# A change to a kernel

A Trainium2 kernel in raw Bass. Each change is traced through the code before it is run; then its result is given, and at the end why.

## The inputs

From the reference program:

~~~python
kernel_name = 'mk_metaformer_d1_conv_nchw128_8407f7'
_drawn_inputs = setup_inputs
def setup_inputs(seed: int = 0):
    np.random.seed(seed)
    _w = jnp.asarray
    def _rec_inputs():
        import jax
        import jax.numpy as jnp
        _gk = jax.random.key(seed)
        x = -8.268e-05 + 0.9999 * jax.random.normal(jax.random.fold_in(_gk, 1), (32, 128, 112, 112), jnp.float32)
        return x
    x = _rec_inputs()
    def _L0_conv_setup():
        import jax, jax.numpy as jnp
        import numpy as np
        from jax import lax
        STRIDE = (1, 1)
        PAD = ((1, 1), (1, 1))
        def ste_sign(x, alpha):
            q = jnp.sign(x)
            e = jnp.tanh(alpha * x)
            return lax.stop_gradient(q - e) + e
        def dwconv(x, w, channels):
            return lax.conv_general_dilated(x, w, window_strides=STRIDE, padding=PAD, dimension_numbers=('NCHW', 'OIHW', 'NCHW'), feature_group_count=channels)
        key = jax.random.key(seed)
        k1, k2 = jax.random.split(key)
        x = jax.random.normal(k1, (32, 128, 112, 112), dtype=jnp.float32)
        weight = jax.random.normal(k2, (128, 1, 3, 3), dtype=jnp.float32)
        alpha_x = jnp.ones((), dtype=jnp.float32)
        alpha_w = jnp.ones((), dtype=jnp.float32)
        return {'x': x, 'weight': weight, 'alpha_x': alpha_x, 'alpha_w': alpha_w}
    _L0_conv_all = _L0_conv_setup()
    _L0_conv_in = {k: v for k, v in _L0_conv_all.items() if k in ('weight', 'alpha_x', 'alpha_w', )}
    del _L0_conv_all
    def _L0_ffn_setup():
        import jax, jax.numpy as jnp
        import numpy as np
        BN_EPS = 1e-05
        key = jax.random.key(seed)
        k1, k2, k3 = jax.random.split(key, 3)
        B, T, I, H = (64, 2048, 128, 128)
        x = jax.random.normal(k1, (B, T, I), dtype=jnp.float32)
        W = jax.random.normal(k2, (H, I), dtype=jnp.float32) * (1.0 / np.sqrt(I))
        V = jnp.linalg.qr(jax.random.normal(k3, (H, H), dtype=jnp.float32))[0]
        gamma = jnp.ones((H,), dtype=jnp.float32)
        beta = jnp.zeros((H,), dtype=jnp.float32)
        return {'x': x, 'W': W, 'V': V, 'gamma': gamma, 'beta': beta}
    _L0_ffn_all = _L0_ffn_setup()
    _L0_ffn_in = {k: v for k, v in _L0_ffn_all.items() if k in ('W', 'V', 'gamma', 'beta', )}
    del _L0_ffn_all
    return {
        "x": x,
        "L0_conv_weight": _L0_conv_in["weight"],
        "L0_conv_alpha_x": _L0_conv_in["alpha_x"],
        "L0_conv_alpha_w": _L0_conv_in["alpha_w"],
        "L0_ffn_W": _L0_ffn_in["W"],
        "L0_ffn_V": _L0_ffn_in["V"],
        "L0_ffn_gamma": _L0_ffn_in["gamma"],
        "L0_ffn_beta": _L0_ffn_in["beta"],
    }
def setup_inputs(seed=0):
    import zlib
    import numpy as np
    out = dict(_drawn_inputs(seed))
    spreads = {'L0_ffn_gamma': (1.0, 0.6), 'L0_ffn_beta': (0.0, 2.0)}
    factors = {'L0_ffn_V': 2.853}
    for name, (base, spread) in spreads.items():
        noise = np.random.default_rng([zlib.crc32(name.encode()), seed]).standard_normal(out[name].shape)
        drawn = base * np.exp(spread * noise) if base else spread * noise
        out[name] = jnp.asarray(drawn.astype(out[name].dtype))
    for name, factor in factors.items():
        out[name] = (out[name] * factor).astype(out[name].dtype)
    return out
~~~

## The kernel

This version passes the check below. Parts that the changes do not touch are left out, as marked.

~~~python
from contextlib import ExitStack
import concourse.bass as bass
from concourse import mybir
F32 = mybir.dt.float32
F32R = mybir.dt.float32r
BF16 = mybir.dt.bfloat16
I32 = mybir.dt.int32
ACT = mybir.ActivationFunctionType
ALU = mybir.AluOpType
AX = mybir.AxisListType
NB, CH, HT, WD = 32, 128, 112, 112
TAPS = 3
CL, WR = 8, 16
# ... lines 14 to 27 stand in the diff
        return
    eng.wait_ge(sem, count)
def conv_phase(nc, x, weight, x2, stat2):
    with ExitStack() as ctx:
        def sb(name, shape, dt=F32):
            return ctx.enter_context(nc.sbuf_tensor(name, shape, dt))
        def ps(name, shape, dt=F32):
            return ctx.enter_context(nc.psum_tensor(name, shape, dt))
        def sem(name):
            return ctx.enter_context(nc.semaphore(name))
        X = sb("X", [128, XBUFS, CC, TN])
# ... lines 39 to 72 stand in the diff
        var1_eps = sem("var1_eps")
        xn_ready, hi_ready, sg_ready, lo_ready = sem("xn_ready"), sem("hi_ready"), sem("sg_ready"), sem("lo_ready")
        conv_done, d_ready, d_added = sem("conv_done"), sem("d_ready"), sem("d_added")
        sq2_ready, sq2_added, x2_ready = sem("sq2_ready"), sem("sq2_added"), sem("x2_ready")
        stat2_summed, stat2_ready, stat2_stored = sem("stat2_summed"), sem("stat2_ready"), sem("stat2_stored")
        block = ctx.enter_context(nc.Block())
        LOAD = 16 * CL * BG
        x_rows = x.rearrange("b (cl cc) h w -> b cl h cc w", cc=CC)
# ... lines 81 to 86 stand in the diff
                top, bottom = isinstance(q, int) and q == 0, isinstance(q, int) and q == BANDS - 1
                lo, hi = (1 if top else 0), (WR - 1 if bottom else WR)
                for cl in range(CL):
                    for b in range(BG):
                        dst = X[cl * WR + lo:cl * WR + hi, buf].rearrange("p c (b w) -> p c b w", b=BG)[:, :, b]
                        src = x_rows[bass.ds(g * BG + b, 1), cl]
                        sp.dma_start(dst, src[0, bass.ds(BR * q - 1 + lo, hi - lo)]).then_inc(x_loaded, 16)
            def store_tile(q, g, buf):
                for cl in range(CL):
                    for b in range(BG):
                        src = X[cl * WR + 1:cl * WR + 1 + BR, buf].rearrange("p c (b w) -> p c b w", b=BG)[:, :, b]
                        sp.dma_start(x2_rows[cl, bass.ds(q, 1), bass.ds(g * BG + b, 1)][0, 0], src).then_inc(x2_stored, 16)
            def store_stats(q, g):
                for s in range(2):
                    src = stat_out[1:1 + BR, s].rearrange("p (b w) -> p b w", b=BG)
                    sp.dma_start(stat2_rows[s, bass.ds(q, 1)][0, :, bass.ds(g * BG, BG)], src).then_inc(stat2_stored, 16)
            sp.wait_ge(x_cleared, 3)
            for cl in range(CL):
# ... lines 105 to 150 stand in the diff
                pool.wait_ge(masks_ready, step)
                nc.gpsimd.affine_select(out=diag[:, dy], in_=diag[:, dy], compare_op=ALU.not_equal, fill=1.0,
                                        base=1 - dy, pattern=[[-1, 128]], channel_multiplier=1).then_inc(masks_ready, 1)
                step += 1
                for base, cm, pat in ((0, 1, [[-WR, CL], [0, WR]]), (WR - 1, -1, [[WR, CL], [0, WR]])):
                    pool.wait_ge(masks_ready, step)
                    nc.gpsimd.affine_select(out=diag[:, dy].rearrange("p (c r) -> p c r", r=WR),
                                            in_=diag[:, dy].rearrange("p (c r) -> p c r", r=WR),
                                            compare_op=ALU.is_ge, fill=0.0, base=base, pattern=pat,
                                            channel_multiplier=cm).then_inc(masks_ready, 1)
                    step += 1
                for ro in (0, WR - 1):
                    pool.wait_ge(masks_ready, step)
                    nc.gpsimd.memset(diag[:, dy].rearrange("p (c r) -> p c r", r=WR)[:, :, ro], 0.0).then_inc(masks_ready, 1)
                    step += 1
            nc.gpsimd.memset(same_row[:, :], 0.0).then_inc(masks_ready, 1)
            nc.gpsimd.memset(row_mask[:, :], 1.0).then_inc(masks_ready, 1)
            nc.gpsimd.memset(eps1[:, :], LN1_EPS).then_inc(masks_ready, 1)
            step += 3
            for k in range(1 - CL, CL):
                pool.wait_ge(masks_ready, step)
                nc.gpsimd.affine_select(out=same_row[:, :], in_=same_row[:, :], compare_op=ALU.not_equal, fill=1.0 / CH,
                                        base=k * WR, pattern=[[-1, 128]], channel_multiplier=1).then_inc(masks_ready, 1)
                step += 1
            for cl in range(CL):
                for q, r in ((0, 0), (BANDS - 1, WR - 1)):
                    pool.wait_ge(masks_ready, step)
                    nc.gpsimd.affine_select(out=row_mask[:, q:q + 1], in_=row_mask[:, q:q + 1], compare_op=ALU.not_equal,
                                            fill=0.0, base=-(cl * WR + r), pattern=[[0, 1]],
                                            channel_multiplier=1).then_inc(masks_ready, 1)
                    step += 1
            pool.wait_ge(masks_ready, step)
# ... lines 183 to 230 stand in the diff
            nc.scalar.activation(band_sg[:, :, :, :].rearrange("p c d m -> p (c d m)"),
# ... lines 232 to 308 stand in the diff
            for cc in range(CC):
                for dx in range(TAPS):
                    for dy in range(TAPS):
                        w1 = wcol[:, cc, dy * TAPS + dx:dy * TAPS + dx + 1]
                        if dy == 0:
                            i = nc.vector.tensor_scalar(full[:, cc, dx], diag[:, dy], w1, None, ALU.mult)
                        else:
                            dve.wait_ge(rstd_step, n)
                            i = nc.vector.scalar_tensor_tensor(full[:, cc, dx], diag[:, dy], w1, full[:, cc, dx],
                                                               ALU.mult, ALU.add)
                        i.then_inc(rstd_step, 1)
                        n += 1
            base = n
            dve.wait_ge(rstd_step, base)
            nc.vector.tensor_copy(band_hi[:, :, :, :].rearrange("p c d m -> p (c d m)"),
                                  full.rearrange("p c d m -> p (c d m)")).then_inc(full_ready, 1)
            dve.wait_ge(full_ready, 1)
            nc.vector.tensor_tensor(band_lo[:, :, :, :].rearrange("p c d m -> p (c d m)"),
                                    full.rearrange("p c d m -> p (c d m)"),
# ... lines 328 to 366 stand in the diff
                else:
# ... lines 368 to 468 stand in the diff
            tile(0, False, True, True)
            with pe.Fori(1, TILES - 2) as t:
                tile(pe.snap(t), True, True, True)
            tile(TILES - 2, True, True, False)
            tile(TILES - 1, True, False, False)
            sum_stats2(TILES - 1)
STEPS = 8
BLOCKS = WD // STEPS
QUAD = 4
IMG_GROUPS = 2
IMGS = NB // IMG_GROUPS
COLS = IMGS * BANDS
PARTS = 3
HALF = BLOCKS // 2
WINDOW_BUFS = 3
TOLERANCE = 2.0 ** -22
def rstd_phase(nc, stat2, rparts):
    with ExitStack() as ctx:
        def sb(name, shape, dt=F32):
            return ctx.enter_context(nc.sbuf_tensor(name, shape, dt))
        def sem(name):
            return ctx.enter_context(nc.semaphore(name))
        moments = sb("moments", [COLS, 2, IMG_GROUPS, BR, WD])
        rstd = sb("rstd", [COLS, IMG_GROUPS, BR, WD])
        work = sb("work", [COLS, IMG_GROUPS, BR, WD])
        ident = sb("ident_r", [128, 128])
        left = sb("left", [WD, BR * IMG_GROUPS, COLS])
        part = [sb(f"part{i}", [WD, BR * IMG_GROUPS, COLS], BF16) for i in range(PARTS)]
        per_bank = 512 // COLS
        banks = BR * IMG_GROUPS // per_bank
        turned = ctx.enter_context(nc.psum_tensor("turned", [WD, banks, per_bank, COLS], F32))
        loaded, ident_ready, squared, var_ready, seeded = (sem(n) for n in ("loaded", "ident_ready", "squared", "var_ready", "seeded"))
        step, rstd_ready, turned_ready, left_ready, parts_stored = (sem(n) for n in ("step", "rstd_done", "turned_ready", "left_ready", "parts_stored"))
        part_ready = sem("part_ready")
        block = ctx.enter_context(nc.Block())
        flat = lambda t: t.rearrange("p g r w -> p (g r w)")
        @block.sync
        def _(sp):
            src = stat2.rearrange("s r (g b) q w -> s g (b q) r w", g=IMG_GROUPS)
            for s in range(2):
                for g in range(IMG_GROUPS):
                    sp.dma_start(moments[:, s, g], src[s, g]).then_inc(loaded, 16)
            dst = rparts.rearrange("r g p j s c -> p (j s) (r g) c")
            for i in range(PARTS):
                sp.wait_ge(part_ready, 1 + i)
                sp.dma_start(dst[i], part[i][:, :, :]).then_inc(parts_stored, 16)
            sp.wait_ge(parts_stored, 16 * PARTS)
        @block.gpsimd
        def _(pool):
            nc.gpsimd.memset(ident[:, :], 0.0).then_inc(ident_ready, 1)
            pool.wait_ge(ident_ready, 1)
            nc.gpsimd.affine_select(out=ident[:, :], in_=ident[:, :], compare_op=ALU.not_equal, fill=1.0, base=0,
                                    pattern=[[-1, 128]], channel_multiplier=1).then_inc(ident_ready, 1)
        @block.scalar
        def _(act):
            act.wait_ge(loaded, 16 * 4)
            nc.scalar.activation(flat(work[:, :, :, :]), flat(moments[:, 0]), ACT.Square).then_inc(squared, 1)
# ... lines 526 to 571 left out
    for part in range(PARTS):
# ... lines 573 to 576 left out
def statistics_phase(nc, x2, rparts, W, V, gamma, beta, wT, vT, bias_q):
    with ExitStack() as ctx:
        def sb(name, shape, dt=F32):
            return ctx.enter_context(nc.sbuf_tensor(name, shape, dt))
        def sem(name):
            return ctx.enter_context(nc.semaphore(name))
        quads = WD // QUAD
        total = BR * IMG_GROUPS * quads
        X = sb("X_stat", [128, IMG_GROUPS, COLS, WD])
# ... lines 586 to 646 left out
        def _(dve):
# ... lines 648 to 656 left out
            def body(row, g, j, first):
                for i in range(2):
# ... lines 659 to 663 left out
                    src = X[:, g, :, bass.ds(j * STEPS + i * QUAD, QUAD)].rearrange("p c s -> p s c")
# ... lines 665 to 717 left out
def scan_phase(nc, x2, rparts, wT, vT, bias_q, out):
    with ExitStack() as ctx:
        def sb(name, shape, dt=F32):
            return ctx.enter_context(nc.sbuf_tensor(name, shape, dt))
        def sem(name):
            return ctx.enter_context(nc.semaphore(name))
        X = sb("X_scan", [128, WINDOW_BUFS, COLS, WD])
        R = sb("R_scan", [128, WINDOW_BUFS, BLOCKS, COLS], BF16)
        T = sb("T_scan", [128, IMG_GROUPS, 2, QUAD, COLS])
        Y = sb("Y", [128, IMG_GROUPS, STEPS, COLS])
# ... lines 728 to 757 left out
        def run_bodies(eng, u, parity, groups, then, body, before_last=None):
            def place(u, parity, g, b):
                window = (u + 1 - g) // 2
                return (IMG_GROUPS * window + g) % WINDOW_BUFS, (parity + 1 - g) % 2 * HALF + b
# ... lines 762 to 796 left out
        def one_by_one_sync(sp):
            src = x2.rearrange("c r b q w -> r q c b w")
            dst = out.rearrange("b c (q r) w -> q r c b w", r=BR)
            def row(n, q, r):
                before, through = sp.snap(n * 16 + 16), sp.snap((n + 1) * BLOCKS + 1)
# ... lines 802 to 821 left out
        def one_by_one_vector(dve):
            nc.vector.memset(y_seq[:, STEPS - 1], 0.0).then_inc(q_y, 1)
            nc.vector.memset(small[:, 3:4], 0.0).then_inc(q_added, 1)
            def body(m, n, q, j):
                part = x_row[:, :, bass.ds(j * STEPS, STEPS)]
# ... lines 827 to 850 left out
        def _(sp):
            sp.wait_ge(pick_ready, 1)
            for g in both:
                src, half = x2_win[BR - 1, g], WD // 2
# ... lines 855 to 860 left out
            def window_through(w, g, refill):
                held = (lambda v: v) if isinstance(w, int) else sp.snap
                buf = held((IMG_GROUPS * w + g) % WINDOW_BUFS)
# ... lines 864 to 866 left out
                if not isinstance(w, int) or w > 0:
                    for b in range(IMGS):
                        src = X[:, bass.ds(buf, 1), b * BANDS:(b + 1) * BANDS][:, 0]
# ... lines 870 to 923 left out
        def _(dve):
            def scale(g, m_next, place, i):
                buf, j = place
                wait(dve, spread_done[g], 2 * m_next + i + 1)
                src = X[:, buf, :, bass.ds(j * STEPS + i * QUAD, QUAD)].rearrange("p c s -> p s c")
                nc.vector.tensor_tensor(T[:, g, i], src, RB[:, g, i], ALU.mult).then_inc(scaled[g], 1)
            def add_states(g, m, place, i):
                buf, j = place
                wait(dve, y_ready[g], m * STEPS + (i + 1) * QUAD)
                part = X[:, buf, :, bass.ds(j * STEPS + i * QUAD, QUAD)]
# ... lines 934 to 941 left out
            def unit(u, parity, groups, then):
                run_bodies(dve, u, parity, groups, then, body, lambda: wait_window(dve, u, parity, then))
                if isinstance(u, int) and u < IMG_GROUPS:
                    last = Y[:, u, STEPS - 1]
# ... lines 946 to 974 left out
        def _(pe):
            def spread(g, place, i, half):
                buf, j = place
# ... lines 978 to 1016 left out
def build(nc, x, conv_weight, W, V, gamma, beta, out):
    x2 = nc.dram_tensor("x2", (CH, BR, NB, BANDS, WD), F32, kind="Internal").ap()
    stat2 = nc.dram_tensor("stat2", (2, BR, NB, BANDS, WD), F32, kind="Internal").ap()
# ... lines 1020 to 1024 left out
        bias = ctx.enter_context(nc.sbuf_tensor("bias", [128, 1], F32))
# ... lines 1026 to 1046 left out
~~~

## The check

Each version is built for the chip and then run in the instruction-level simulator with its race detector on. The run must end, and the outputs must be finite and agree with the reference within bounds. A version can fail by a data race, a semaphore race, a deadlock, NaN or inf, wrong values, a read of memory that it has not written, or a refusal by the build. The simulator fills memory that was never written with NaN and refuses most reads of bytes that still belong to an earlier tile.

## Change 1, to the kernel above

~~~diff
--- before.py
+++ after.py
@@ -14,14 +14,17 @@
 CC = CH // CL
 BR = WR - 2
 BANDS = HT // BR
-BG = 4
+BG = 2
 GROUPS = NB // BG
 TILES = BANDS * GROUPS
 TN = BG * WD
-PAIRS = CC // 2
+SC = 4
+SLOTS = CC // SC
+BC = 2
+BANKS = SC // BC
 PITCH = WD + 2
-LEAD = 1
-XBUFS = 3
+LEAD = 2
+XBUFS = 6
 LN1_EPS, LN2_EPS, BN_EPS = 1e-6, 1e-5, 1e-5
 def wait(eng, sem, count):
     if isinstance(count, int) and count <= 0:
@@ -39,34 +42,35 @@
         band_hi = sb("band_hi", [128, CC, TAPS, 128], F32R)
         band_lo = sb("band_lo", [128, CC, TAPS, 128], F32R)
         band_sg = sb("band_sg", [128, CC, TAPS, 128], F32R)
-        xn = sb("xn", [128, 2, 2, TN])
-        xn_hi = sb("xn_hi", [128, 2, 2, BG, PITCH], F32R)
-        xn_lo = sb("xn_lo", [128, 2, 2, BG, PITCH], F32R)
-        xn_sg = sb("xn_sg", [128, 2, 2, BG, PITCH], F32R)
-        acc_sq1 = sb("acc_sq1", [128, 2, TN])
-        acc_sq2 = sb("acc_sq2", [128, 2, TN])
-        acc_d = sb("acc_d", [128, 2, TN])
+        xn = sb("xn", [128, 2, SC, TN])
+        xn_hi = sb("xn_hi", [128, 2, SC, BG, PITCH], F32R)
+        xn_lo = sb("xn_lo", [128, 2, SC, BG, PITCH], F32R)
+        xn_sg = sb("xn_sg", [128, 2, SC, BG, PITCH], F32R)
+        acc_sq1 = sb("acc_sq1", [128, SC, TN])
+        acc_sq2 = sb("acc_sq2", [128, SC, TN])
+        acc_d = sb("acc_d", [128, SC, TN])
         mean1 = sb("mean1", [128, XBUFS, TN])
-        rstd1 = sb("rstd1", [128, TN])
+        rstd1 = sb("rstd1", [128, 2, TN])
         newton = sb("newton", [128, TN])
         stat_out = sb("stat_out", [WR, 2, TN])
         same_row = sb("same_row", [128, 128])
         masks = sb("masks", [128, BANDS + 1])
         row_mask = masks[:, 0:BANDS]
         eps1 = masks[:, BANDS:BANDS + 1]
-        conv = ps("conv", [128, 2, 512])
-        sq = ps("sq", [128, 2, 512])
-        sq2b = ps("sq2b", [128, 2, 512])
-        stats = ps("stats", [128, 2, 512])
-        full = X[:, 2].rearrange("p c n -> p (c n)")[:, 0:CC * TAPS * 128].rearrange(
-            "p (c d m) -> p c d m", c=CC, d=TAPS)
-        diag = X[:, 1].rearrange("p c n -> p (c n)")[:, 0:TAPS * 128].rearrange("p (d m) -> p d m", m=128)
-        wcol = X[:, 1].rearrange("p c n -> p (c n)")[:, TAPS * 128:TAPS * 128 + CC * TAPS * TAPS].rearrange(
-            "p (c k) -> p c k", c=CC)
+        conv = ps("conv", [128, BANKS, 512])
+        sq = ps("sq", [128, BANKS, 512])
+        sq2b = ps("sq2b", [128, BANKS, 512])
+        stats = ps("stats", [128, 2, 2, 256])
+        mean_sum, var_sum, stats2_sum = stats[:, 0, 0, 0:TN], stats[:, 1, 0, 0:TN], stats[:, :, 1, 0:TN]
+        spare = X[:, 2:XBUFS].rearrange("p x c n -> p (x c n)")
+        diag = spare[:, 0:TAPS * 128].rearrange("p (d m) -> p d m", m=128)
+        wcol = spare[:, TAPS * 128:TAPS * 128 + CC * TAPS * TAPS].rearrange("p (c k) -> p c k", c=CC)
+        full_at = CC * TN
+        full = spare[:, full_at:full_at + CC * TAPS * 128].rearrange("p (c d m) -> p c d m", c=CC, d=TAPS)
         x_loaded, x2_stored = sem("x_loaded"), sem("x2_stored")
         w_loaded, masks_ready, full_ready = sem("w_loaded"), sem("masks_ready"), sem("full_ready")
         band_ready, pads_zero = sem("band_ready"), sem("pads_zero")
-        x_cleared = sem("x_cleared")
+        x_cleared, tile_in = sem("x_cleared"), sem("tile_in")
         mean1_summed, mean1_ready = sem("mean1_summed"), sem("mean1_ready")
         centered, sq1_ready, sq1_added = sem("centered"), sem("sq1_ready"), sem("sq1_added")
         var1_summed, seed_ready, rstd_step, rstd_ready = sem("var1_summed"), sem("seed_ready"), sem("rstd_step"), sem("rstd_ready")
@@ -81,6 +85,19 @@
         x2_rows = x2.rearrange("(cl cc) r b q w -> cl q b r cc w", cc=CC)
         stat2_rows = stat2.rearrange("s r b q w -> s q r b w")
         flat = lambda t: t.rearrange("p a b -> p (a b)")
+        def lead_of(t, k, has_next, has_next2):
+            s = k + LEAD
+            if s < SLOTS:
+                return (t + 1, s) if has_next else None
+            return (t + 2, s - SLOTS) if has_next2 else None
+        def before(t, k, by, has_prev):
+            if k >= by:
+                return t, k - by
+            return (t - 1, SLOTS + k - by) if has_prev else None
+        def following(t, k, has_next):
+            if k + 1 < SLOTS:
+                return t, k + 1
+            return (t + 1, 0) if has_next else None
         @block.sync
         def _(sp):
             def load_tile(q, g, buf):
@@ -105,46 +122,54 @@
                 src = weight[cl * CC:(cl + 1) * CC].rearrange("c o i j -> o (c i j)")
                 sp.dma_start(wcol[cl * WR:(cl + 1) * WR].rearrange("p c k -> p (c k)"),
                              src.broadcast_to([WR, CC * TAPS * TAPS])).then_inc(w_loaded, 16)
-            load_tile(0, 0, 0)
-            sp.wait_ge(band_ready, 2)
-            sp.wait_ge(mean1_summed, 1)
-            load_tile(0, 1, 1)
-            sp.wait_ge(mean1_summed, 2)
-            load_tile(0, 2, 2)
+            for n in range(XBUFS - 1):
+                if n == 2:
+                    sp.wait_ge(band_ready, 2)
+                load_tile(0, n, n)
+                if n < XBUFS - 2:
+                    sp.wait_ge(x_loaded, (n + 1) * LOAD)
+                    sp.sem_inc(tile_in, 1)
             def wait_then_address(sem, count):
                 wait(sp, sem, count)
                 sp.wait_ge(band_ready, 2)
             def step(t, q, g, load_q, load_g):
                 def held(value):
                     return value if isinstance(value, int) else sp.snap(value)
-                buf = held(t % XBUFS)
-                x2_count, stat2_count = held((t + 1) * PAIRS), held(t + 1)
-                summed_count, stored_count = held(t + XBUFS), held((t + 1) * LOAD)
+                buf, load_buf = held(t % XBUFS), held((t + XBUFS - 1) % XBUFS)
+                x2_count, stat2_count = held((t + 1) * SLOTS), held(t + 1)
+                loaded_count, stored_count = held((t + XBUFS - 1) * LOAD), held(t * LOAD)
+                if not isinstance(t, int) or t + XBUFS - 1 <= TILES:
+                    wait(sp, x_loaded, loaded_count)
+                    sp.sem_inc(tile_in, 1)
+                wait_then_address(x2_stored, stored_count)
                 if load_q is not None:
-                    wait_then_address(mean1_summed, summed_count)
+                    load_tile(load_q, load_g, load_buf)
                 wait_then_address(x2_ready, x2_count)
                 store_tile(q, g, buf)
                 wait_then_address(stat2_ready, stat2_count)
                 store_stats(q, g)
-                if load_q is not None:
-                    wait_then_address(x2_stored, stored_count)
-                    load_tile(load_q, load_g, buf)
-            ahead = GROUPS - XBUFS
-            for t in range(ahead):
-                step(t, 0, t, 0, t + XBUFS)
-            with sp.Fori(ahead, TILES - GROUPS - XBUFS) as t:
+            def place(n):
+                return (n // GROUPS, n % GROUPS) if n < TILES else (None, None)
+            ahead = XBUFS - 1
+            peeled = GROUPS - ahead
+            for t in range(peeled):
+                step(t, 0, t, *place(t + ahead))
+            with sp.Fori(peeled, TILES - GROUPS - ahead) as t:
                 t = sp.snap(t)
-                step(t, t // GROUPS, t % GROUPS, (t + XBUFS) // GROUPS, (t + XBUFS) % GROUPS)
-            for t in range(TILES - GROUPS - XBUFS, TILES):
-                n = t + XBUFS
-                step(t, t // GROUPS, t % GROUPS, *((n // GROUPS, n % GROUPS) if n < TILES else (None, None)))
+                step(t, t // GROUPS, t % GROUPS, (t + ahead) // GROUPS, (t + ahead) % GROUPS)
+            with sp.Fori(TILES - GROUPS - ahead, TILES - ahead) as t:
+                t = sp.snap(t)
+                step(t, t // GROUPS, t % GROUPS, BANDS - 1, t - (TILES - GROUPS - ahead))
+            for t in range(TILES - ahead, TILES):
+                step(t, *place(t), None, None)
             sp.wait_ge(x2_stored, TILES * LOAD)
             sp.wait_ge(stat2_stored, TILES * 32)
         @block.gpsimd
         def _(pool):
-            nc.gpsimd.memset(X[:, 1], 0.0).then_inc(masks_ready, 1)
-            nc.gpsimd.memset(X[:, 2, CC - 3:CC], 0.0).then_inc(x_cleared, 1)
+            nc.gpsimd.memset(X[:, 2:4], 0.0).then_inc(masks_ready, 1)
+            nc.gpsimd.memset(X[:, 4:XBUFS], 0.0).then_inc(x_cleared, 1)
             pool.wait_ge(masks_ready, 1)
+            pool.wait_ge(x_cleared, 1)
             nc.gpsimd.memset(newton[:, 0:1], 0.0).then_inc(x_cleared, 1)
             step = 1
             for dy in range(TAPS):
@@ -183,48 +208,46 @@
             for ring in (xn_hi, xn_lo, xn_sg):
                 for side in (0, PITCH - 1):
                     nc.gpsimd.memset(ring[:, :, :, :, side].bitcast(F32), 0.0).then_inc(pads_zero, 1)
+            def mean_of(t):
+                return mean1[:, t % XBUFS].unsqueeze(1).broadcast_to([128, SC, TN])
             def center(t, k):
                 if k == 0:
                     wait(pool, mean1_ready, t + 1)
-                part = X[:, t % XBUFS, 2 * k:2 * k + 2]
-                nc.gpsimd.tensor_tensor(part, part, mean1[:, t % XBUFS].unsqueeze(1).broadcast_to([128, 2, TN]),
-                                        ALU.subtract).then_inc(centered, 1)
+                part = X[:, t % XBUFS, SC * k:SC * (k + 1)]
+                nc.gpsimd.tensor_tensor(part, part, mean_of(t), ALU.subtract).then_inc(centered, 1)
             def low_part(t, k):
-                n = t * PAIRS + k
+                n = t * SLOTS + k
                 wait(pool, hi_ready, n + 1)
-                wait(pool, conv_done, 2 * (n - 1))
-                nc.gpsimd.tensor_tensor(xn_lo[:, k % 2, :, :, 1:1 + WD], xn[:, k % 2].rearrange("p c (b w) -> p c b w", b=BG),
-                                        xn_hi[:, k % 2, :, :, 1:1 + WD].bitcast(F32), ALU.subtract).then_inc(lo_ready, 1)
+                wait(pool, conv_done, BANKS * (n - 1))
+                for c in range(SC):
+                    i = nc.gpsimd.tensor_tensor(xn_lo[:, k % 2, c, :, 1:1 + WD], xn[:, k % 2, c].rearrange("p (b w) -> p b w", b=BG),
+                                                xn_hi[:, k % 2, c, :, 1:1 + WD].bitcast(F32), ALU.subtract)
+                i.then_inc(lo_ready, 1)
             def add_mean(t, k):
-                n = t * PAIRS + k
+                n = t * SLOTS + k
                 wait(pool, d_added, n + 1)
                 wait(pool, sq2_ready, n + 1)
-                part = X[:, t % XBUFS, 2 * k:2 * k + 2]
-                nc.gpsimd.tensor_tensor(part, part, mean1[:, t % XBUFS].unsqueeze(1).broadcast_to([128, 2, TN]),
-                                        ALU.add).then_inc(x2_ready, 1)
+                part = X[:, t % XBUFS, SC * k:SC * (k + 1)]
+                nc.gpsimd.tensor_tensor(part, part, mean_of(t), ALU.add).then_inc(x2_ready, 1)
             def tile(t, has_prev, has_next, has_next2):
-                for k in range(PAIRS):
-                    s = k + LEAD
-                    if s < PAIRS:
-                        if has_next:
-                            center(t + 1, s)
-                    elif has_next2:
-                        center(t + 2, s - PAIRS)
-                    low_part(t, k)
-                    if k > 0:
-                        add_mean(t, k - 1)
-                    elif has_prev:
-                        add_mean(t - 1, PAIRS - 1)
-            for k in range(PAIRS):
+                for k in range(SLOTS):
+                    for work, at in ((low_part, following(t, k, has_next)),
+                                     (center, lead_of(t, k, has_next, has_next2)),
+                                     (add_mean, before(t, k, 2, has_prev))):
+                        if at is not None:
+                            work(*at)
+            for k in range(SLOTS):
                 center(0, k)
             for k in range(LEAD):
                 center(1, k)
+            low_part(0, 0)
             tile(0, False, True, True)
             with pool.Fori(1, TILES - 2) as t:
                 tile(pool.snap(t), True, True, True)
             tile(TILES - 2, True, True, False)
             tile(TILES - 1, True, False, False)
-            add_mean(TILES - 1, PAIRS - 1)
+            add_mean(TILES - 1, SLOTS - 2)
+            add_mean(TILES - 1, SLOTS - 1)
         @block.scalar
         def _(act):
             act.wait_ge(full_ready, 1)
@@ -232,77 +255,75 @@
                                  full.rearrange("p c d m -> p (c d m)"), ACT.Sign).then_inc(band_ready, 1)
             def copy_mean(t):
                 wait(act, mean1_summed, t + 1)
-                wait(act, x2_ready, (t - XBUFS + 1) * PAIRS)
-                nc.scalar.activation(mean1[:, t % XBUFS], stats[:, 0, 0:TN], ACT.Copy).then_inc(mean1_ready, 1)
+                wait(act, x2_ready, (t - 3) * SLOTS + 1)
+                nc.scalar.activation(mean1[:, t % XBUFS], mean_sum, ACT.Copy).then_inc(mean1_ready, 1)
             def square1(t, k):
-                n = t * PAIRS + k
+                n = t * SLOTS + k
                 wait(act, centered, n + 1)
                 wait(act, sq1_added, n)
-                nc.scalar.activation(sq[:, :, 0:TN], X[:, t % XBUFS, 2 * k:2 * k + 2], ACT.Square).then_inc(sq1_ready, 1)
+                nc.scalar.activation(sq[:, :, 0:BC * TN], X[:, t % XBUFS, SC * k:SC * (k + 1)].rearrange(
+                    "p (b c) n -> p b (c n)", b=BANKS), ACT.Square).then_inc(sq1_ready, 1)
             def seed(t):
                 wait(act, var1_summed, t + 1)
-                nc.scalar.activation(stats[:, 1, 0:TN], stats[:, 1, 0:TN], ACT.Identity, bias=eps1[:, 0:1]).then_inc(var1_eps, 1)
+                nc.scalar.activation(var_sum, var_sum, ACT.Identity, bias=eps1[:, 0:1]).then_inc(var1_eps, 1)
                 wait(act, var1_eps, t + 1)
-                wait(act, xn_ready, t * PAIRS)
-                nc.scalar.activation(rstd1[:, :], stats[:, 1, 0:TN], ACT.Abs_reciprocal_sqrt).then_inc(seed_ready, 1)
+                wait(act, xn_ready, (t - 1) * SLOTS)
+                nc.scalar.activation(rstd1[:, t % 2], var_sum, ACT.Abs_reciprocal_sqrt).then_inc(seed_ready, 1)
                 wait(act, seed_ready, 2 * t + 1)
-                nc.scalar.activation(newton[:, :], rstd1[:, :], ACT.Square).then_inc(seed_ready, 1)
-            def split(t, k):
-                n = t * PAIRS + k
+                nc.scalar.activation(newton[:, :], rstd1[:, t % 2], ACT.Square).then_inc(seed_ready, 1)
+            def high_part(t, k):
+                n = t * SLOTS + k
                 wait(act, xn_ready, n + 1)
-                wait(act, conv_done, 2 * (n - 1))
-                src = xn[:, k % 2].rearrange("p c (b w) -> p c b w", b=BG)
-                for c in range(2):
-                    i = nc.scalar.activation(xn_hi[:, k % 2, c, :, 1:1 + WD], src[:, c], ACT.Copy)
+                wait(act, conv_done, BANKS * (n - 1))
+                for c in range(SC):
+                    i = nc.scalar.activation(xn_hi[:, k % 2, c, :, 1:1 + WD], xn[:, k % 2, c].rearrange("p (b w) -> p b w", b=BG), ACT.Copy)
                 i.then_inc(hi_ready, 1)
-                for c in range(2):
-                    i = nc.scalar.activation(xn_sg[:, k % 2, c, :, 1:1 + WD], src[:, c], ACT.Sign)
+            def signs(t, k):
+                for c in range(SC):
+                    i = nc.scalar.activation(xn_sg[:, k % 2, c, :, 1:1 + WD], xn[:, k % 2, c].rearrange("p (b w) -> p b w", b=BG), ACT.Sign)
                 i.then_inc(sg_ready, 1)
             def square2(t, k):
-                n = t * PAIRS + k
-                wait(act, d_ready, 2 * n + 2)
+                n = t * SLOTS + k
+                wait(act, d_ready, BANKS * (n + 1))
                 wait(act, sq2_added, n)
-                nc.scalar.activation(sq2b[:, :, 0:TN], X[:, t % XBUFS, 2 * k:2 * k + 2], ACT.Square).then_inc(sq2_ready, 1)
+                nc.scalar.activation(sq2b[:, :, 0:BC * TN], X[:, t % XBUFS, SC * k:SC * (k + 1)].rearrange(
+                    "p (b c) n -> p b (c n)", b=BANKS), ACT.Square).then_inc(sq2_ready, 1)
             def copy_stats(t):
                 wait(act, stat2_summed, t + 1)
                 wait(act, stat2_stored, 32 * t)
-                nc.scalar.activation(stat_out[:, :, :], stats[0:WR, :, 0:TN], ACT.Copy).then_inc(stat2_ready, 1)
+                nc.scalar.activation(stat_out[:, :, :], stats2_sum[0:WR], ACT.Copy).then_inc(stat2_ready, 1)
             def tile(t, has_prev, has_next, has_next2):
-                for k in range(PAIRS):
-                    s = k + LEAD
-                    split(t, k)
-                    if s < PAIRS:
-                        if has_next:
-                            square1(t + 1, s)
-                    elif has_next2:
-                        square1(t + 2, s - PAIRS)
-                    if k > 0:
-                        square2(t, k - 1)
-                    elif has_prev:
-                        square2(t - 1, PAIRS - 1)
-                    if k == 2 and has_prev:
+                for k in range(SLOTS):
+                    if k == 2 and has_next2:
+                        copy_mean(t + 2)
+                    for work, at in ((high_part, following(t, k, has_next)), (signs, following(t, k, has_next)),
+                                     (square1, lead_of(t, k, has_next, has_next2)),
+                                     (square2, before(t, k, 1, has_prev))):
+                        if at is not None:
+                            work(*at)
+                    if k == 1 and has_prev:
                         copy_stats(t - 1)
-                    if k == 6 and has_next2:
-                        copy_mean(t + 2)
-                    if k == 7 and has_next:
+                    if k == 2 and has_next:
                         seed(t + 1)
             copy_mean(0)
-            for k in range(PAIRS):
+            for k in range(SLOTS):
                 square1(0, k)
             copy_mean(1)
             seed(0)
             for k in range(LEAD):
                 square1(1, k)
+            high_part(0, 0)
+            signs(0, 0)
             tile(0, False, True, True)
             with act.Fori(1, TILES - 2) as t:
                 tile(act.snap(t), True, True, True)
             tile(TILES - 2, True, True, False)
             tile(TILES - 1, True, False, False)
-            square2(TILES - 1, PAIRS - 1)
+            square2(TILES - 1, SLOTS - 1)
             copy_stats(TILES - 1)
         @block.vector
         def _(dve):
-            nc.vector.memset(X[:, 0], 0.0).then_inc(x_cleared, 1)
+            nc.vector.memset(X[:, 0:2], 0.0).then_inc(x_cleared, 1)
             dve.wait_ge(w_loaded, 16 * CL)
             dve.wait_ge(masks_ready, 1 + 5 * TAPS)
             n = 0
@@ -328,39 +349,42 @@
                                     band_hi[:, :, :, :].rearrange("p c d m -> p (c d m)").bitcast(F32),
                                     ALU.subtract).then_inc(band_ready, 1)
             dve.wait_ge(masks_ready, 1 + 5 * TAPS + 3 + 2 * CL - 1 + 2 * CL)
+            def banks(tensor):
+                return tensor.rearrange("p (b c) n -> p b (c n)", b=BANKS)
             def add_square1(t, k):
-                n = t * PAIRS + k
+                n = t * SLOTS + k
                 wait(dve, sq1_ready, n + 1)
                 if k == 0:
                     wait(dve, var1_summed, t)
-                    nc.vector.tensor_copy(acc_sq1[:, :, :], sq[:, :, 0:TN]).then_inc(sq1_added, 1)
+                    nc.vector.tensor_copy(banks(acc_sq1[:, :, :]), sq[:, :, 0:BC * TN]).then_inc(sq1_added, 1)
                 else:
                     wait(dve, sq1_added, n)
-                    nc.vector.tensor_tensor(acc_sq1[:, :, :], acc_sq1[:, :, :], sq[:, :, 0:TN], ALU.add).then_inc(sq1_added, 1)
+                    nc.vector.tensor_tensor(banks(acc_sq1[:, :, :]), banks(acc_sq1[:, :, :]), sq[:, :, 0:BC * TN],
+                                            ALU.add).then_inc(sq1_added, 1)
             def finish_rstd(t, q):
                 wait(dve, seed_ready, 2 * t + 2)
-                nc.vector.tensor_tensor(newton[:, :], newton[:, :], stats[:, 1, 0:TN], ALU.mult).then_inc(rstd_step, 1)
+                nc.vector.tensor_tensor(newton[:, :], newton[:, :], var_sum, ALU.mult).then_inc(rstd_step, 1)
                 wait(dve, rstd_step, base + 2 * t + 1)
                 nc.vector.tensor_scalar(newton[:, :], newton[:, :], -0.5, 1.5, ALU.mult, ALU.add).then_inc(rstd_step, 1)
                 wait(dve, rstd_step, base + 2 * t + 2)
-                nc.vector.scalar_tensor_tensor(rstd1[:, :], rstd1[:, :], row_mask[:, bass.ds(q, 1)], newton[:, :],
+                nc.vector.scalar_tensor_tensor(rstd1[:, t % 2], rstd1[:, t % 2], row_mask[:, bass.ds(q, 1)], newton[:, :],
                                                ALU.mult, ALU.mult).then_inc(rstd_ready, 1)
             def normalize(t, k):
-                n = t * PAIRS + k
+                n = t * SLOTS + k
                 wait(dve, rstd_ready, t + 1)
                 wait(dve, sg_ready, n - 1)
                 wait(dve, lo_ready, n - 1)
-                nc.vector.tensor_tensor(xn[:, k % 2], X[:, t % XBUFS, 2 * k:2 * k + 2],
-                                        rstd1[:, :].unsqueeze(1).broadcast_to([128, 2, TN]), ALU.mult).then_inc(xn_ready, 1)
-            def add_conv(t, k, c):
-                n = 2 * (t * PAIRS + k) + c
-                part = X[:, t % XBUFS, 2 * k + c]
+                nc.vector.tensor_tensor(xn[:, k % 2], X[:, t % XBUFS, SC * k:SC * (k + 1)],
+                                        rstd1[:, t % 2].unsqueeze(1).broadcast_to([128, SC, TN]), ALU.mult).then_inc(xn_ready, 1)
+            def add_conv(t, k, bank):
+                n = BANKS * (t * SLOTS + k) + bank
+                part = X[:, t % XBUFS, SC * k + BC * bank:SC * k + BC * (bank + 1)].rearrange("p c n -> p (c n)")
                 wait(dve, conv_done, n + 1)
-                nc.vector.tensor_tensor(part, part, conv[:, c, 0:TN], ALU.add).then_inc(d_ready, 1)
+                nc.vector.tensor_tensor(part, part, conv[:, bank, 0:BC * TN], ALU.add).then_inc(d_ready, 1)
             def sum_d(t, k):
-                n = t * PAIRS + k
-                part = X[:, t % XBUFS, 2 * k:2 * k + 2]
-                wait(dve, d_ready, 2 * n + 2)
+                n = t * SLOTS + k
+                part = X[:, t % XBUFS, SC * k:SC * (k + 1)]
+                wait(dve, d_ready, BANKS * (n + 1))
                 if k == 0:
                     wait(dve, stat2_summed, t)
                     nc.vector.tensor_scalar(acc_d[:, :, :], part, 1.0, None, ALU.mult).then_inc(d_added, 1)
@@ -368,101 +392,103 @@
                     wait(dve, d_added, n)
                     nc.vector.tensor_tensor(acc_d[:, :, :], acc_d[:, :, :], part, ALU.add).then_inc(d_added, 1)
             def add_square2(t, k):
-                n = t * PAIRS + k
+                n = t * SLOTS + k
                 wait(dve, sq2_ready, n + 1)
                 if k == 0:
-                    nc.vector.tensor_copy(acc_sq2[:, :, :], sq2b[:, :, 0:TN]).then_inc(sq2_added, 1)
+                    wait(dve, stat2_summed, t)
+                    nc.vector.tensor_copy(banks(acc_sq2[:, :, :]), sq2b[:, :, 0:BC * TN]).then_inc(sq2_added, 1)
                 else:
                     wait(dve, sq2_added, n)
-                    nc.vector.tensor_tensor(acc_sq2[:, :, :], acc_sq2[:, :, :], sq2b[:, :, 0:TN], ALU.add).then_inc(sq2_added, 1)
+                    nc.vector.tensor_tensor(banks(acc_sq2[:, :, :]), banks(acc_sq2[:, :, :]), sq2b[:, :, 0:BC * TN],
+                                            ALU.add).then_inc(sq2_added, 1)
             def tile(t, q_next, has_prev, has_next, has_next2):
-                for k in range(PAIRS):
-                    s = k + LEAD
-                    normalize(t, k)
-                    before = (t, k - 1) if k >= 1 else (t - 1, PAIRS - 1) if has_prev else None
-                    before2 = (t, k - 2) if k >= 2 else (t - 1, PAIRS + k - 2) if has_prev else None
-                    if before is not None:
-                        add_conv(*before, 0)
-                    if before2 is not None:
-                        add_square2(*before2)
-                    if s < PAIRS:
-                        if has_next:
-                            add_square1(t + 1, s)
-                    elif has_next2:
-                        add_square1(t + 2, s - PAIRS)
-                    if before is not None:
-                        add_conv(*before, 1)
-                        sum_d(*before)
-                if has_next:
-                    finish_rstd(t + 1, q_next)
-            for k in range(PAIRS):
+                for k in range(SLOTS):
+                    done = before(t, k, 1, has_prev)
+                    ahead, stat = following(t, k, has_next), lead_of(t, k, has_next, has_next2)
+                    if ahead is not None:
+                        normalize(*ahead)
+                    if done is not None:
+                        add_conv(*done, 0)
+                        add_conv(*done, 1)
+                    if stat is not None:
+                        add_square1(*stat)
+                    if done is not None:
+                        sum_d(*done)
+                        add_square2(*done)
+                    if k == 2 and has_next:
+                        finish_rstd(t + 1, q_next)
+            for k in range(SLOTS):
                 add_square1(0, k)
             finish_rstd(0, 0)
             for k in range(LEAD):
                 add_square1(1, k)
+            normalize(0, 0)
             tile(0, 0, False, True, True)
             with dve.Fori(1, TILES - 2) as t:
                 t = dve.snap(t)
                 tile(t, dve.snap((t + 1) // GROUPS), True, True, True)
             tile(TILES - 2, BANDS - 1, True, True, False)
             tile(TILES - 1, None, True, False, False)
-            for c in range(2):
-                add_conv(TILES - 1, PAIRS - 1, c)
-            sum_d(TILES - 1, PAIRS - 1)
-            add_square2(TILES - 1, PAIRS - 2)
-            add_square2(TILES - 1, PAIRS - 1)
+            for bank in range(BANKS):
+                add_conv(TILES - 1, SLOTS - 1, bank)
+            sum_d(TILES - 1, SLOTS - 1)
+            add_square2(TILES - 1, SLOTS - 1)
         @block.tensor
         def _(pe):
             pe.wait_ge(masks_ready, 1 + 5 * TAPS + 3 + 2 * CL - 1)
-            def sum_mean(t, first, last):
-                if first == 0:
-                    wait(pe, x_loaded, (t + 1) * LOAD)
-                    wait(pe, stat2_ready, t - 2)
-                for c in range(first, last):
-                    i = nc.tensor.matmul(stats[:, 0, 0:TN], same_row[:, :], X[:, t % XBUFS, c], start=c == 0, stop=c == CC - 1)
-                if last == CC:
+            def sum_mean(t, part):
+                if part == 0:
+                    wait(pe, tile_in, t + 1)
+                    wait(pe, mean1_ready, t)
+                for c in range(part * CC // 2, (part + 1) * CC // 2):
+                    i = nc.tensor.matmul(mean_sum, same_row[:, :], X[:, t % XBUFS, c], start=c == 0, stop=c == CC - 1)
+                if part == 1:
                     i.then_inc(mean1_summed, 1)
             def sum_var(t):
-                wait(pe, sq1_added, (t + 1) * PAIRS)
-                wait(pe, stat2_ready, t - 1)
-                for c in range(2):
-                    i = nc.tensor.matmul(stats[:, 1, 0:TN], same_row[:, :], acc_sq1[:, c], start=c == 0, stop=c == 1)
+                wait(pe, sq1_added, (t + 1) * SLOTS)
+                wait(pe, rstd_ready, t)
+                for c in range(SC):
+                    i = nc.tensor.matmul(var_sum, same_row[:, :], acc_sq1[:, c], start=c == 0, stop=c == SC - 1)
                 i.then_inc(var1_summed, 1)
             def sum_stats2(t):
-                wait(pe, sq2_added, (t + 1) * PAIRS)
-                wait(pe, d_added, (t + 1) * PAIRS)
-                wait(pe, mean1_ready, min(t + 3, TILES) if isinstance(t, int) else t + 3)
-                wait(pe, rstd_ready, min(t + 2, TILES) if isinstance(t, int) else t + 2)
-                for c in range(2):
-                    nc.tensor.matmul(stats[:, 0, 0:TN], same_row[:, :], acc_d[:, c], start=c == 0, stop=c == 1)
-                for c in range(2):
-                    i = nc.tensor.matmul(stats[:, 1, 0:TN], same_row[:, :], acc_sq2[:, c], start=c == 0, stop=c == 1)
+                wait(pe, sq2_added, (t + 1) * SLOTS)
+                wait(pe, d_added, (t + 1) * SLOTS)
+                wait(pe, stat2_ready, t)
+                for c in range(SC):
+                    nc.tensor.matmul(stats2_sum[:, 0], same_row[:, :], acc_d[:, c], start=c == 0, stop=c == SC - 1)
+                for c in range(SC):
+                    i = nc.tensor.matmul(stats2_sum[:, 1], same_row[:, :], acc_sq2[:, c], start=c == 0, stop=c == SC - 1)
                 i.then_inc(stat2_summed, 1)
             def convolve(t, k):
-                n = t * PAIRS + k
+                n = t * SLOTS + k
                 wait(pe, sg_ready, n + 1)
                 wait(pe, lo_ready, n + 1)
-                for c in range(2):
-                    wait(pe, d_ready, 2 * n + c - 1)
+                for c in range(SC):
+                    bank, at = c // BC, c % BC * TN
+                    if c % BC == 0:
+                        wait(pe, d_ready, BANKS * (n - 1) + bank + 1)
                     todo = [(m, ring, dx) for dx in range(TAPS)
                             for m, ring in ((band_sg, xn_hi), (band_sg, xn_lo), (band_hi, xn_sg), (band_lo, xn_sg))]
                     for j, (m, ring, dx) in enumerate(todo):
-                        i = nc.tensor.matmul(conv[:, c, 0:TN], m[:, 2 * k + c, dx], ring[:, k % 2, c, :, dx:dx + WD],
+                        i = nc.tensor.matmul(conv[:, bank, at:at + TN], m[:, SC * k + c, dx], ring[:, k % 2, c, :, dx:dx + WD],
                                              start=j == 0, stop=j == len(todo) - 1)
-                    i.then_inc(conv_done, 1)
+                    if c % BC == BC - 1:
+                        i.then_inc(conv_done, 1)
             def tile(t, has_prev, has_next, has_next2):
-                for k in range(PAIRS):
+                for k in range(SLOTS):
                     convolve(t, k)
-                    if k == 0 and has_prev:
+                    if k == 1 and has_prev:
                         sum_stats2(t - 1)
-                    if has_next2 and k in (4, 5):
-                        sum_mean(t + 2, (k - 4) * CC // 2, (k - 3) * CC // 2)
-                    if k == PAIRS - 1 - LEAD and has_next:
+                    if has_next2 and k == 0:
+                        sum_mean(t + 2, 0)
+                        sum_mean(t + 2, 1)
+                    if k == 1 and has_next:
                         sum_var(t + 1)
-            sum_mean(0, 0, CC)
-            sum_var(0)
-            pe.wait_ge(mean1_ready, 1)
-            sum_mean(1, 0, CC)
+            for t in range(2):
+                for part in range(2):
+                    sum_mean(t, part)
+                if t == 0:
+                    sum_var(0)
             pe.wait_ge(band_ready, 2)
             pe.wait_ge(full_ready, 1)
             pe.wait_ge(pads_zero, 6)
~~~

### Trace

1. The hunks in order.
   - Constants: BG 4→2, so GROUPS 16, TILES 128, TN 224, SC 4, SLOTS 4, BC 2, BANKS 2, LEAD 2, XBUFS 6, LOAD 16·8·2 = 256.
   - Buffers: `xn*` and `acc_*` hold SC channels, `rstd1` gains two slots, `stats` becomes [128,2,2,256], and `diag`, `wcol` and `full` move into `spare` = X[:, 2:6]. A semaphore `tile_in` is new.
   - Helpers `lead_of`, `before` and `following` are added.
   - Sync: five prologue loads, `tile_in` increments, stores five tiles behind the loads.
   - GpSimd: the clears are split over `masks_ready` and `x_cleared` with a new `pool.wait_ge(x_cleared, 1)`; `center`, `low_part` and `add_mean` are rescheduled.
   - Scalar: `copy_mean`, `seed`, `high_part`, `signs`, `copy_stats` are reordered.
   - Vector: the clear is X[:, 0:2]; bank views and a new order.
   - Tensor: waits change to `tile_in`, `mean1_ready`, `rstd_ready`, `stat2_ready`; two channels share one conv bank.

2. Space. X is 6·16·224·4 = 86016 bytes, as 3·16·448·4 was. The bands, `xn`, rings, accumulators, `mean1` and `rstd1` keep their totals. `newton` falls by 896 and `stat_out` by 1792, so the total falls. PSUM holds 2+2+2 banks plus `stats` at 2·2·256·4 = 4096 bytes, which is 2 more: eight. A conv group writes columns 0..223 or 224..447, inside one bank.

3. Setup views. `spare` has 4·3584 = 14336 elements. `diag` ends at 384 and `wcol` at 528, both in X[:, 2]. `full` runs from 3584 to 9728, which is all of X[:, 3] and 2560 elements of X[:, 4]. Loads 2, 3 and 4 follow `sp.wait_ge(band_ready, 2)`, after both readers of `full` have finished. Loads 0 and 1 touch only X[:, 0:2]. Nothing overlaps there.

4. Loads. The prologue waits 256, 512, 768, 1024 on `x_loaded` with one tile in flight each time, giving `tile_in` 4. Step 0 waits 1280 and makes it 5. Increments continue through t = 123, where t + 5 = 128, for a total of 128. Step t loads buffer (t+5)%6 = (t-1)%6 after `x2_stored` reaches t·256, so tile t-1 has left it. The last load is tile 127 at t = 122. The counts are exact.

5. Could the pipeline hang? In PE tile t the order is conv 0, `sum_mean(t+2)`, conv 1, `sum_stats2(t-1)`, `sum_var(t+1)`, conv 2, conv 3. `sum_stats2(t-1)` needs `d_added` 4t, which DVE gives at k = 0. `sum_var(t+1)` needs `square1(t+1, 3)`, which ACT issues at k = 1. `seed(t+1)` and `finish_rstd(t+1)` come at k = 2, and `normalize(t+1, 0)` at k = 3. `copy_mean(t+2)` needs `x2_ready` 4(t-1)+1, which the pool reaches at k = 2 of tile t-1. No cycle shows in the first, middle or last tile.

6. Ring reuse. `normalize` of slot n waits `sg_ready` and `lo_ready` n-1, which release xn slot n-2; `high_part` and `low_part` wait `conv_done` 2(n-1). `signs` follows `high_part` on ACT under that same wait. `rstd1[:, t % 2]` is rewritten after `xn_ready` (t-1)·4, when tile t-2 is normalised. These close.

7. Setup clears. The pool writes:
   `nc.gpsimd.memset(X[:, 2:4], 0.0).then_inc(masks_ready, 1)`
   `nc.gpsimd.memset(X[:, 4:XBUFS], 0.0).then_inc(x_cleared, 1)`
   then waits `masks_ready` 1 and `x_cleared` 1. DVE separately issues `nc.vector.memset(X[:, 0:2], 0.0).then_inc(x_cleared, 1)`. Which increment satisfies the wait for 1? Nothing orders the two. DVE clears 7168 elements straight away; the pool clears 7168 in X[:, 2:4] and only then 7168 in X[:, 4:6]. DVE's increment can come first, and the pool passes the wait with its own second clear unfinished. Before the change nothing waited for a partial value of `x_cleared`: its one printed wait was for the full 3 on sync. This wait is thus one that different increments can meet.

8. Does anything depend on it? DVE writes `full` after `masks_ready` 16, and part of `full` lies in X[:, 4], whose clear signals only `x_cleared`. The sole chain from that clear to DVE is the pool's ambiguous wait followed by its mask instructions. The Trainium skill's GPSIMD page says consecutive Pool instructions are not a barrier between Q7 cores, and tells the author to put a wait on the producer's completion semaphore between them. So the chain rests on the unsound wait, and the write of `full` is unordered with the clear as well.

9. Shared banks in `stats`. Bank 0 holds `mean_sum` and `stats2_sum[:, 0]`; bank 1 holds `var_sum` and `stats2_sum[:, 1]`. Can a start flag damage an open group? PE issues each group whole, so no group is open when another starts. Bank 0: `copy_mean(t+2)` follows `copy_stats(t-1)` on ACT, and `sum_mean(t+3)` waits `mean1_ready` t+3, so that closes.

10. Bank 1: `copy_stats(t-1)` reads `stats2_sum[0:WR]` after `stat2_summed` t. PE goes from `sum_stats2(t-1)` straight to `sum_var(t+1)`, whose waits are `sq1_added` 4(t+2) and `rstd_ready` t+1. Neither covers `copy_stats(t-1)`, because `square1(t+1, 3)` precedes it on ACT. The old `wait(pe, stat2_ready, t - 1)` is gone. A PE write and an ACT read can then fall in one bank and quadrant, which the Trainium skill's PSUM page calls a collision even at disjoint columns. This is a second, later fault, dependent on timing.

11. Ranking. The `x_cleared` wait stands in the first few instructions and is ambiguous on every schedule; the overwrite of X[:, 4] follows from it. The bank 1 overlap needs tile 1 or later and close timing. The forecast is a semaphore race on `x_cleared` reported first, with a data race as the nearest alternative.

Verdict before the run: it fails with a semaphore race (chance of passing: 14 in 100).

### Result

The version failed with a semaphore race.

~~~text
SemaphoreRace: Pool (I-1607) waits for semaphore $107 x_cleared >= 1, which can be met by Pool (I-1604) (incremented it to 1) and also by DVE (I-2485) (incremented it to 2): on hardware the wait may pass after either.
~~~

## Trying a fix

Step 7 found this fault: Pool I-1604 is the clear of X[:, 4:XBUFS], DVE I-2485 the clear of X[:, 0:2], and either can meet Pool I-1607, `pool.wait_ge(x_cleared, 1)`. One Pool clear of X[:, 2:XBUFS], counted by `masks_ready`, leaves `x_cleared` two increments, both awaited by sync.

~~~diff
--- before.py
+++ after.py
@@ -118,5 +118,5 @@
                     src = stat_out[1:1 + BR, s].rearrange("p (b w) -> p b w", b=BG)
                     sp.dma_start(stat2_rows[s, bass.ds(q, 1)][0, :, bass.ds(g * BG, BG)], src).then_inc(stat2_stored, 16)
-            sp.wait_ge(x_cleared, 3)
+            sp.wait_ge(x_cleared, 2)
             for cl in range(CL):
                 src = weight[cl * CC:(cl + 1) * CC].rearrange("c o i j -> o (c i j)")
@@ -167,8 +167,6 @@
         @block.gpsimd
         def _(pool):
-            nc.gpsimd.memset(X[:, 2:4], 0.0).then_inc(masks_ready, 1)
-            nc.gpsimd.memset(X[:, 4:XBUFS], 0.0).then_inc(x_cleared, 1)
+            nc.gpsimd.memset(X[:, 2:XBUFS], 0.0).then_inc(masks_ready, 1)
             pool.wait_ge(masks_ready, 1)
-            pool.wait_ge(x_cleared, 1)
             nc.gpsimd.memset(newton[:, 0:1], 0.0).then_inc(x_cleared, 1)
             step = 1
~~~

Every mask step and the `full` writes now follow the whole clear through `masks_ready`, whose total is unchanged. Sync awaits both remaining `x_cleared` increments, and the `newton` one follows the Pool clear. No space is added. A left-out `x_cleared` wait for 3 would hang, which is unlikely. Step 10's overlap in bank 1 of `stats`, at disjoint columns, stays and may be the next message if the check guards whole banks; this is the main doubt. Chance of passing: 71 in 100.

The patched version failed with a data race.

~~~text
PsumBankConflict: PSUM bank conflict (core 0): Activation READ(stats) and the earlier PE WRITE(stats) both use PSUM bank 7, partitions 0-31, and nothing orders them: the earlier instruction is PE instruction #372 and engine Activation is only synchronized with PE instructions through #368. Two engines may not access one 2048-byte PSUM bank within the same 32-partition quadrant at the same time, reads included and whether or not their bytes overlap (here partitions 0-127 on PE and 0-15 on Activation): the bank is one single-ported RAM per partition and the hardware does not arbitrate. On trn2 the NEFF runs to completion and NRT reports TRAINIUM_NC_ERROR_TYPE_PSUM_COLLISION (NRT_EXEC_COMPLETED_WITH_ERR, code 1004), a colliding read can return corrupted data and a colliding Activation or DVE write is mostly dropped; measured for every pairing of a PE write, an Activation read or write and a DVE read or write in one block, clean across quadrants and across banks. Order the two with a semaphore wait, or put them on different banks. (neuron-cc's scheduler fences such pairs, in a pass conco
~~~

### A second try, on top of the first

The first try's cause was right: the semaphore race is gone, and the bank fault of step 10, hidden by it, shows. Bank 7 is the second bank of `stats`, holding `var_sum` and `stats2_sum[:, 1]`. The Activation read of partitions 0-15 is `copy_stats`. PE #372 is likely the last of the SC = 4 matmuls of `sum_var`, four after #368, the end of `sum_stats2`, which is all that ACT awaits. In PE tile t at k = 1, `sum_var(t + 1)` follows `sum_stats2(t - 1)` and no wait covers `copy_stats(t - 1)`, since the change replaced `wait(pe, stat2_ready, t - 1)`. Restoring that line beside `rstd_ready` supplies the order; moving `var_sum` would need a ninth bank. The first bank needs nothing: `sum_mean` awaits a `copy_mean` that follows `copy_stats` on ACT.

~~~diff
--- before.py
+++ after.py
@@ -445,4 +445,5 @@
             def sum_var(t):
                 wait(pe, sq1_added, (t + 1) * SLOTS)
+                wait(pe, stat2_ready, t - 1)
                 wait(pe, rstd_ready, t)
                 for c in range(SC):
~~~

In tile t the new wait asks for `stat2_ready` t, which `copy_stats(t - 1)` gives. Before it ACT needs conv slots 0 and 1 of tile t at most, both issued by PE before the wait, so no cycle appears; counts of 0 or less are skipped. `sum_stats2(t)` comes after `finish_rstd(t + 1)` through the slots of tile t + 1. What remains is a fault that this message still hid, or a value error. Chance of passing: 83 in 100.

The patched version passed the check.

The last result confirms both patches together; the patched version was not run on a chip. The second cures a real hazard; the first removes a wait that only the check objected to, as shown below. The wait in `sum_var(t)` asks for exactly `copy_stats(t - 2)`, and holds back `sum_var(t)` and what PE issues after it until that read is done. The second try was wrong that moving `var_sum` would need a ninth bank: swapping it with `stats2_sum[:, 0]` keeps to eight banks, though the pairs that then share a bank, such as `sum_var(t + 1)` and `copy_mean(t + 2)`, would need waits of their own. The single clear from the first try gives up the separate signal for X[:, 4:XBUFS]; dropping the Pool wait alone, with sync still waiting for 3, is another repair for that fault. The first patch never passed without the second.

## Why change 1 failed

A wait for at least 1 on a semaphore that two unordered engines increment does not say which clear has finished; that rule comes from the first message.

The wait guarded nothing needed. Sync waits with `sp.wait_ge(x_cleared, 3)` for all three increments, the clear of X[:, 4:XBUFS] among them, before it issues the weight loads, and DVE writes `full` only after `dve.wait_ge(w_loaded, 16 * CL)`. The earlier version had the same chain: its clear of X[:, 2, CC - 3:CC] began at element 5824, while `full` ran to 6144. An early pass would start the `newton` memset and the mask steps behind it sooner, all disjoint from X[:, 4:XBUFS], so for this fault the checker alone objects.

The second fault is a real hazard. Two engines must be ordered on one bank and quadrant, even at disjoint columns; the rule is in the second message and the Trainium skill's PSUM page. Before the change `sum_var(t)` waited `stat2_ready` t - 1.

The trace in hindsight. The forecast was right; step 7 decided it. Step 10's bank 1 overlap was right too, and the run after the first patch reported it. The check reports it because nothing orders the pair; close timing, as step 11 asks, matters only for a collision on a chip.

Step 8 is false: "the chain rests on the unsound wait", and the write is "unordered with the clear". Its "sole chain" overlooks the one through sync: the clear raises `x_cleared`, sync waits for the full 3 before the weight loads, and DVE waits for `w_loaded` before it writes `full`. Step 11 repeats it: "the overwrite of X[:, 4] follows from it"; no such overwrite follows.

To carry over. When a wait is added for fewer increments than a semaphore receives, list the increments that it does not count, and check that each is ordered after the wait or after the increments that it counts; then ask separately whether the wait protected any access at all, following every chain of waits, those through sync and a DMA included. When a PSUM wait is removed, check the pair by bank and quadrant, not by columns.
